# A change to a kernel

A Trainium2 kernel in Tile for eight cores. Each change is traced through the code before it is run; then its result is given, and at the end why.

## The inputs

From the reference program:

~~~python
kernel_name = 'mk_adaln_d1_jaxref_r8_930825'
~~~

The reference program's inputs, by name, type and shape, before any split over the cores:

~~~text
L0_attn_hidden_states: bfloat16 [1, 1024, 512]
L0_attn_wq: bfloat16 [512, 512]
L0_attn_bq: bfloat16 [512]
L0_attn_wk: bfloat16 [512, 512]
L0_attn_bk: bfloat16 [512]
L0_attn_wv: bfloat16 [512, 512]
L0_attn_bv: bfloat16 [512]
L0_attn_wl: bfloat16 [512, 512]
L0_attn_bl: bfloat16 [512]
L0_ffn_gate: bfloat16 [8, 16]
L0_ffn_kernel: bfloat16 [512, 512]
L0_ffn_bias: bfloat16 [512]
L0_ffn_lora_A: bfloat16 [16, 32, 512]
L0_ffn_lora_B: bfloat16 [16, 512, 32]
L0_ffn_lora_A_shared: bfloat16 [32, 512]
L0_ffn_lora_B_shared: bfloat16 [512, 32]
L0_c: bfloat16 [1, 512]
L0_wmod: bfloat16 [512, 3072]
~~~

## The kernel

This version passes the check below.

~~~python
from contextlib import ExitStack
from concourse import bass, mybir, libnrt
from concourse.libnrt import CoreAddress, get_dma_mask_from_physical, logical_to_physical_core_id
BF = mybir.dt.bfloat16
F32 = mybir.dt.float32
ALU = mybir.AluOpType
ACTF = mybir.ActivationFunctionType
AX = mybir.AxisListType
GROUPS = [list(range(8))]
MESH = ("core_a", "core_b", "hbm")
def input_shard_spec():
    return {
        "L0_attn_hidden_states": (None, MESH, None),
        "L0_ffn_gate": (MESH, None),
        "L0_wmod": (None, MESH),
    }
def kernel(tc, ins, outs):
    ins = {k: v[tuple(slice(None) for _ in v.shape)] for k, v in ins.items()}
    with ExitStack() as stack:
        sb = stack.enter_context(tc.sbuf_pool(name="sb", bufs=1))
        banks = {b: stack.enter_context(tc.psum_pool(name="bank" + b, bufs=1)) for b in "ABCDEFGH"}
        stack.enter_context(tc.manual_schedule())
        body(tc, ins, outs[0], sb, banks)
def body(tc, ins, out, sb, banks):
    nc = tc.nc
    V, S, G, PE, SP = nc.vector, nc.scalar, nc.gpsimd, nc.tensor, nc.sync
    qd = [slice(r * 32, (r + 1) * 32) for r in range(4)]
    def t(shape, dt, name):
        return sb.tile(shape, dt, name=name)
    def psum(bank, shape, dt, name):
        return banks[bank].tile(shape, dt, name=name, tag=bank)
    one = nc.const_aps.tensor(1.0, [128, 512], BF)
    S.preload_act_table_set("natural_log_exp_and_others")
    x = t([128, 512], BF, "x")
    c4 = t([128, 4], BF, "c4")
    wm = t([128, 4, 384], BF, "wm")
    w = {n: [t([128, 2, 512], BF, f"w{n}{h}") for h in range(2)] for n in "kqv"}
    kern = t([128, 4, 512], BF, "kern")
    la = t([128, 4, 512], BF, "la")
    lb = t([128, 64, 32], BF, "lb")
    lbs = t([64, 16, 32], BF, "lbs")
    gbc = t([128, 16], BF, "gbc")
    ash = t([128, 512], BF, "ash")
    bcat = t([128, 512], BF, "bcat")
    brow = t([128, 512], BF, "brow")
    def load_w(n, h):
        src = ins["L0_attn_w" + n].rearrange("(c p) i -> p c i", p=128)
        return SP.dma_start(out=w[n][h][:], in_=src[:, 2 * h:2 * h + 2])
    SP.dma_start(out=c4[:], in_=ins["L0_c"][0].rearrange("(p k) -> p k", p=128))
    SP.dma_start(out=wm[:], in_=ins["L0_wmod"].rearrange("(p k) c -> p k c", p=128))
    SP.dma_start(out=gbc[:], in_=ins["L0_ffn_gate"].to_broadcast([128, 16]))
    SP.dma_start(out=x[:], in_=ins["L0_attn_hidden_states"][0])
    load_w("k", 0)
    load_w("k", 1)
    load_w("q", 0)
    V.memset(brow[:], 0.0)
    for i, n in enumerate("kqv"):
        SP.dma_start(out=brow[i:i + 1, :], in_=ins["L0_attn_b" + n][None, :])
    wps = psum("F", [128, 256], F32, "wps")
    def fill(n):
        for _ in range(n):
            PE.matmul(wps[:], one[:, 0:128], one[:, 0:256], start=True, stop=True)
    fill(15)
    ident = t([128, 128], BF, "ident")
    G.memset(ident[:], 0.0)
    G.affine_select(out=ident[:], in_=ident[:], compare_op=ALU.not_equal, fill=1.0, base=0,
                    pattern=[[-1, 128]], channel_multiplier=1)
    qp = t([128, 32, 32], BF, "qp")
    kp = t([128, 32, 32], BF, "kp")
    nmean = t([128, 128], BF, "nmean")
    s4 = t([128, 4, 32], BF, "s4")
    eps = t([128, 1], F32, "eps")
    i32 = t([128, 32], F32, "i32")
    i8 = t([128, 8], F32, "i8")
    m4 = t([128, 4], F32, "m4")
    m16 = t([128, 16], F32, "m16")
    vbd0 = t([128, 2304], BF, "vbd")
    vbd = vbd0[:].rearrange("p (s r t) -> p s r t", s=32, r=4)
    kbd0 = t([128, 4096], BF, "kbd")
    kbd = kbd0[:].rearrange("p (s r t) -> p s r t", s=32, r=4)
    V.memset(s4[:], 0.0)
    V.memset(eps[:], 1e-5)
    V.memset(kp[:, :, 16:32], 0.0)
    V.tensor_reduce(i32[:], ident[:].rearrange("p (r q) -> p q r", q=32), AX.X, ALU.add)
    V.tensor_reduce(m4[:], ident[:].rearrange("p (r q) -> p r q", q=32), AX.X, ALU.add)
    V.tensor_reduce(m16[:], ident[:].rearrange("p (n g) -> p n g", g=8), AX.X, ALU.add)
    V.tensor_reduce(i8[:], ident[:].rearrange("p (n g) -> p g n", g=8), AX.X, ALU.add)
    V.memset(bcat[64:128], 0.0)
    V.memset(ash[:], 0.0)
    e4 = t([128, 4], F32, "e4")
    S.activation(e4[:], c4[:], ACTF.Exp, scale=-1.0)
    V.tensor_scalar(e4[:], e4[:], 1.0, None, ALU.add)
    V.reciprocal(e4[:], e4[:])
    V.tensor_tensor(e4[:], e4[:], c4[:], ALU.mult)
    V.tensor_copy(s4[:, :, 0], e4[:])
    V.tensor_tensor(s4[:, :, 1], e4[:], s4[:, :, 0], ALU.subtract)
    S.activation(vbd0[:, 0:2048].rearrange("p (a b) -> p a b", b=512), one.unsqueeze(1).to_broadcast([128, 4, 512]), ACTF.Copy, scale=0.0)
    S.activation(vbd0[:, 2048:2304], one[:, 0:256], ACTF.Copy, scale=0.0)
    V.memset(qp[:, :, 16:32], 0.0)
    V.memset(nmean[:], 0.0)
    pv = t([128, 2], BF, "pv")
    V.memset(pv[64:128], 0.0)
    V.memset(pv[64:65, 0:1], 1.0)
    pn = t([128, 4], F32, "pn")
    pg = t([128, 1], F32, "pg")
    tmp = t([128, 4, 4], F32, "tmp")
    tmp2 = t([128, 16], F32, "tmp2")
    V.tensor_tensor(tmp[:], gbc[:].rearrange("p (k n) -> p k n", n=4), m4[:].unsqueeze(1).to_broadcast([128, 4, 4]), ALU.mult)
    V.tensor_tensor(tmp2[:], gbc[:], m16[:], ALU.mult)
    V.tensor_reduce(pn[:], tmp[:], AX.X, ALU.add)
    V.tensor_reduce(pg[:], tmp2[:], AX.X, ALU.add)
    mrow_p = psum("A", [96, 128], F32, "mrow_p")
    for k in range(4):
        for c in range(3):
            PE.matmul(mrow_p[c * 32:(c + 1) * 32], s4[:, k], wm[:, k, c * 128:(c + 1) * 128], start=k == 0, stop=k == 3,
                      skip_group_check=True)
    mrow = t([67, 128], BF, "mrow")
    mrow_i = S.activation(mrow[:], mrow_p[0:67], ACTF.Identity, bias=i32[0:67, 2:3])
    fill(3)
    mall = t([67, 8, 128], BF, "mall")
    def stats(src, name, mid=None):
        st = t([128, 6], F32, "st" + name)
        mv = t([128, 2], F32, "mv" + name)
        rstd = t([128, 1], F32, "rstd" + name)
        V.bn_stats(st[:], src)
        V.bn_aggr(mv[:], st[:])
        S.activation(rstd[:], mv[:, 1:2], ACTF.Ln, bias=eps[:])
        S.activation(rstd[:], rstd[:], ACTF.Exp, scale=-0.5)
        return mv, rstd
    with tc.collective(replica_groups=GROUPS, shared_outs=[mall[:]], sems=1) as cc:
        (rs,) = cc.sems
        inc = cc.remote_dma_broadcast_einops(mall[:], mrow[:], remote_sem=rs, repeat="R p c -> S p R c")
        mv1, rstd1 = stats(x[:], "1")
        cc.wait_inc(rs, inc, acquire=[mall[:]])
    G.memset(kbd0[:].bitcast(F32), 0.0)
    for r in range(4):
        G.memset(vbd[qd[r], :, r, 16], 1.0)
    sync = mybir.DependencyInfo(mybir.DependencyClass.Sync, mybir.DependencyReason.DATA)
    dma = load_w("q", 1)
    tc.add_manual_dep(dma.ins, mrow_i.ins.name, sync, reason="let the exchange go first")
    load_w("v", 0)
    load_w("v", 1)
    SP.dma_start(out=lbs[32:64], in_=ins["L0_ffn_lora_B_shared"].rearrange("(p j) r -> p j r", j=16))
    SP.dma_start(out=kern[:], in_=ins["L0_ffn_kernel"].rearrange("(k p) o -> p k o", p=128))
    SP.dma_start(out=lb[:], in_=ins["L0_ffn_lora_B"].rearrange("n (g o) r -> (n g) o r", g=8))
    SP.dma_start(out=bcat[64:65, :], in_=ins["L0_ffn_bias"][None, :])
    SP.dma_start(out=ash[0:32, :], in_=ins["L0_ffn_lora_A_shared"])
    SP.dma_start(out=la[:], in_=ins["L0_ffn_lora_A"].rearrange("n r i -> (n r) i").rearrange("(k p) i -> p k i", p=128))
    gsel = t([128, 4, 32], BF, "gsel")
    gsel2 = t([128, 8], BF, "gsel2")
    xh = t([128, 512], BF, "xh")
    sel = t([96, 3, 3], BF, "sel")
    d32 = ident[0:96, 0:96].rearrange("p (c q) -> p c q", q=32)
    V.tensor_tensor(sel[:, 2], d32[:, :, 0], d32[:, :, 1], ALU.add)
    for i in range(2):
        V.tensor_tensor(sel[:, i], sel[:, 2], d32[:, :, 2], ALU.add)
    V.tensor_copy(sel[:, 0, 0:1], sel[:, 2, 0:1])
    V.tensor_copy(sel[:, 1, 2:3], sel[:, 2, 2:3])
    gcol = t([128, 128], BF, "gcol")
    V.memset(gcol[:], 0.0)
    V.tensor_scalar(xh[:], x[:], mv1[:, 0:1], rstd1[:], ALU.subtract, ALU.mult)
    wT = {n: t([128, 4, 512], BF, "wT" + n) for n in "kqv"}
    def transpose_w(n, half, bank, kcs=(0, 1, 2, 3)):
        tp = psum(bank, [128, len(kcs), 2, 128], BF, "tp")
        for i, kc in enumerate(kcs):
            for o in range(2):
                PE.transpose(tp[:, i, o], w[n][half][:, o, kc * 128:(kc + 1) * 128], ident[:])
        dst = wT[n][:].rearrange("p k (h f) -> p k h f", h=2)[:, kcs[0]:kcs[-1] + 1, half]
        return lambda copy, ks=slice(0, len(kcs)): copy(dst[:, ks], tp[:, ks].rearrange("p k o f -> p k (o f)"))
    transpose_w("k", 0, "B")(S.copy)
    fill(2)
    transpose_w("k", 1, "C", (0, 1))(V.tensor_copy)
    transpose_w("k", 1, "D", (2, 3))(S.copy)
    xt_p = [psum("E", [128, 3, 128], BF, "xt_p"), psum("G", [128, 1, 128], BF, "xt_p")]
    for k in range(4):
        PE.transpose(xt_p[k // 3][:, k % 3], xh[:, k * 128:(k + 1) * 128], ident[:])
    cols_p = psum("A", [128, 9], F32, "cols_p")
    cols = t([128, 24], F32, "cols")
    def columns(dst, rs):
        for r in rs:
            PE.matmul(dst[:, 3 * r:3 * r + 3], mall[:, r], sel[0:67, {1: 0, 2: 1}.get(r % 4, 2)], start=True, stop=True)
    columns(cols_p, (0, 1, 2))
    V.tensor_copy(cols[:, 0:9], cols_p[:])
    def swap(ap):
        return ap.rearrange("p (c r g) -> p r c g", c=4, r=4)
    def natural(ap):
        return ap.rearrange("p (r c g) -> p r c g", c=4, r=4)
    class Half:
        def __init__(self, n, h, bank):
            self.n, self.cs = n, slice(h * 256, (h + 1) * 256)
            self.p = psum(bank, [128, 256], F32, f"p{n}{h}")
            PE.matmul(self.p[:], ident[:, "kqv".index(n):"kqv".index(n) + 1].to_broadcast([128, 128]), brow[:, self.cs],
                      start=True, stop=False)
        def run(self, lhs, kcs=(0, 1, 3, 2), last=True):
            for kc in kcs:
                PE.matmul(self.p[:], lhs[:, kc], wT[self.n][:, kc, self.cs], start=False, stop=last and kc == kcs[-1])
    hT = t([128, 4, 128], BF, "hT")
    for k in (0, 1, 2):
        V.tensor_scalar(swap(hT[:, k]), natural(xt_p[k // 3][:, k % 3]), cols[:, 4 + k:5 + k], cols[:, k:k + 1], ALU.mult, ALU.add)
    for k in (3,):
        S.activation(swap(hT[:, k]), natural(xt_p[k // 3][:, k % 3]), ACTF.Identity, scale=cols[:, 4 + k:5 + k], bias=cols[:, k:k + 1])
    for k in range(3):
        G.tensor_scalar(gsel[:, k], i32[:], pn[:, k:k + 1], None, ALU.mult)
    transpose_w("q", 0, "B")(S.copy)
    kh = [Half("k", 0, "C"), Half("k", 1, "D")]
    cols2_p = psum("A", [128, 24], F32, "cols2_p")
    columns(cols2_p, (3, 4, 5, 6, 7))
    sg = t([128, 2, 4], F32, "sg")
    ag = t([128, 2, 4], F32, "ag")
    colb = t([128, 4, 2], BF, "colb")
    graw = cols[:].rearrange("p (j k) -> p j k", k=4)[:, 2:6:3]
    V.tensor_copy(cols[:, 9:24], cols2_p[:, 9:24])
    V.tensor_scalar(sg[:], graw, 0.0, 0.5, ALU.is_ge, ALU.subtract)
    V.scalar_tensor_tensor(ag[:], graw, -1.0, graw, ALU.mult, ALU.max)
    V.tensor_copy(colb[:].rearrange("p k j -> p j k"), cols[:, 12:20].rearrange("p (j k) -> p j k", k=4))
    V.scalar_tensor_tensor(gcol[:, 0:8].rearrange("p (j k) -> p j k", k=4), ag[:], 0.25, sg[:], ALU.max, ALU.mult)
    def heads(tile, h):
        return tile[:, h * 16:(h + 1) * 16, 0:16]
    def evac_heads(dst, half, h):
        S.copy(heads(dst, h), half.p[:].rearrange("p (h d) -> p h d", d=16))
    def block_transpose(dst, src, h):
        V.transpose(dst[:, :, h * 16:(h + 1) * 16].rearrange("p s h -> p h s"), src[:, h * 16:(h + 1) * 16])
    kT = t([128, 32, 32], BF, "kT")
    qT = t([128, 32, 32], BF, "qT")
    grow = t([128, 128], BF, "grow")
    def words(ap):
        return ap.bitcast(mybir.dt.uint32)
    def block_diagonal(eng, r, ts=slice(0, 32)):
        eng.tensor_copy(words(kbd[qd[r], :, r, ts]), words(kT[qd[r], :, ts]))
    qh = [Half("q", 0, "H"), None]
    for h in range(2):
        kh[h].run(hT)
        evac_heads(kp, kh[h], h)
        block_transpose(kT, kp, h)
    transpose_w("q", 1, "E", (0, 1))(S.copy)
    transpose_w("q", 1, "G", (2, 3))(S.copy)
    block_diagonal(V, 0)
    qh[1] = Half("q", 1, "B")
    qh[0].run(hT)
    evac_heads(qp, qh[0], 0)
    block_transpose(qT, qp, 0)
    for h in range(2):
        for r in (1, 2, 3):
            block_diagonal(G, r, slice(h * 16, (h + 1) * 16))
    G.tensor_scalar(gsel[:, 3], i32[:], pn[:, 3:4], None, ALU.mult)
    G.tensor_scalar(gsel2[:], i8[:], pg[:], None, ALU.mult)
    grow_p = psum("A", [128, 128], BF, "grow_p")
    PE.transpose(grow_p[:], gcol[:], ident[:])
    evv0 = transpose_w("v", 0, "C", (0, 1))
    qh[1].run(hT)
    S.activation(grow[:], grow_p[:], ACTF.Copy, scale=2.0)
    evv0(S.copy)
    evac_heads(qp, qh[1], 1)
    evv0 = transpose_w("v", 0, "E", (2, 3))
    block_transpose(qT, qp, 1)
    def gate_rows(j, bank):
        gp = psum(bank, [128, 512], F32, "gp")
        for k in range(4):
            jk = j * 4 + k
            PE.matmul(gp[:, k * 128:(k + 1) * 128], ident[:, jk:jk + 1].to_broadcast([128, 128]), grow[:], start=True, stop=True)
        gt = t([128, 512], BF, f"gate{j}")
        return gt, lambda: S.copy(gt[:], gp[:])
    gb, evgb = gate_rows(1, "A")
    evv1 = transpose_w("v", 1, "D")
    evv0(S.copy)
    evgb()
    evv1(V.tensor_copy)
    kg = t([128, 4, 512], BF, "kg")
    vs = t([128, 16, 32], BF, "vs")
    vh = [Half("v", 0, "G"), None]
    vh[0].run(hT, (0, 1), last=False)
    scs = []
    for b in range(2):
        sc = psum("HB"[b], [128, 4, 4, 32], F32, "sc")
        for a in range(4):
            for c in range(4):
                s32 = c * 8 + b * 4 + a
                PE.matmul(sc[c * 32:(c + 1) * 32, a], qT[:, s32], kbd[:, s32], start=a == 0, stop=False,
                          skip_group_check=True)
        scs.append(sc)
    nms = []
    for b in range(2):
        nm = t([128, 16], BF, f"nm{b}")
        V.tensor_reduce(nm[:], scs[b][:].rearrange("p a r t -> p (a r) t"), AX.X, ALU.max, negate=True)
        nms.append(nm)
    Ps = []
    def softmax_exp(b):
        PE.matmul(scs[b][:].rearrange("p a r t -> p (a r) t"), ident[:], nms[b][:].unsqueeze(2).to_broadcast([128, 16, 32]),
                  start=False, stop=True, skip_group_check=True)
        P = t([128, 16, 32], BF, f"P{b}")
        S.activation(P[:], scs[b][:].rearrange("p a r t -> p (a r) t"), ACTF.Exp, scale=0.25)
        Ps.append(P)
    bT_p = psum("E", [128, 16, 8], F32, "bT_p")
    for g in range(16):
        PE.matmul(bT_p[:, g], lb[:, 4 * g:4 * g + 4], gsel2[:], start=True, stop=True)
    vh[0].run(hT, (3, 2))
    S.copy(vs[:, :, 0:16], vh[0].p[:].rearrange("p (t d) -> p d t", d=16))
    vh[1] = Half("v", 1, "C")
    softmax_exp(0)
    vh[1].run(hT)
    S.copy(vs[:, :, 16:32], vh[1].p[:].rearrange("p (t d) -> p d t", d=16))
    softmax_exp(1)
    V.transpose(bcat[32:64, :].rearrange("r (p j) -> r j p", j=16), lbs[32:64])
    aT = t([128, 4, 128], BF, "aT")
    V.memset(aT[:, :, 64:128], 0.0)
    PT = [t([128, 4, 128], BF, f"PT{b}") for b in range(2)]
    PT_p = [psum("GC"[b], [128, 4, 128], BF, "PT_p") for b in range(2)]
    def transpose_P(b):
        for a in range(4):
            PE.transpose(PT_p[b][:, a], Ps[b][:, 4 * a:4 * a + 4].rearrange("p r t -> p (r t)"), ident[:])
    zu_p = psum("D", [2, 512], F32, "zu_p")
    def zu_part(ks):
        for k in ks:
            PE.matmul(zu_p[:], colb[:, k], kg[:, k], start=k == 0, stop=False)
    def value_blocks(eng, r):
        eng.tensor_copy(words(vbd[qd[r], :, r, 0:16]), words(vT[qd[r]]))
    vT = t([128, 32, 16], BF, "vT")
    V.transpose(vT[:].rearrange("p s d -> p d s"), vs[:])
    for k in range(4):
        G.tensor_tensor(kg[:, k], kern[:, k], gb[:], ALU.mult)
        if k == 2:
            value_blocks(G, 2)
    transpose_P(0)
    S.copy(PT[0][:], PT_p[0][:])
    zu_part((0,))
    ga, evga = gate_rows(0, "A")
    transpose_P(1)
    for r in (0, 1):
        value_blocks(V, r)
    S.copy(vbd[qd[3], :, 3, 0:16], vT[qd[3]])
    V.tensor_copy(PT[1][:], PT_p[1][:])
    bv = bcat[0:32, :].rearrange("r (og g c) -> r c g og", og=8, c=4)
    for c in range(4):
        S.copy(bv[:, c], bT_p[qd[c]])
    G.tensor_tensor(bcat[:], bcat[:], gb[:], ALU.mult)
    cps = []
    for b in range(2):
        cp = psum("HB"[b], [128, 4, 4, 17], F32, "cp")
        for a in range(4):
            for c in range(4):
                s32 = c * 8 + b * 4 + a
                PE.matmul(cp[qd[c], :, a], PT[b][:, a, qd[c]], vbd[:, s32, :, 0:17], start=True, stop=True,
                          skip_group_check=True)
        cps.append(cp)
    aT_p = psum("C", [128, 4, 64], F32, "aT_p")
    for k in range(4):
        ks = slice(k * 128, (k + 1) * 128)
        for c in range(4):
            PE.matmul(aT_p[:, k, 0:32], la[:, c, ks], gsel[:, c], start=c == 0, stop=c == 3)
        PE.matmul(aT_p[:, k, 32:64], ash[:, ks], ident[:, 0:32], start=True, stop=True)
    S.copy(aT[:, :, 0:64], aT_p[:])
    evga()
    zu_part((1, 2))
    p_p = psum("G", [128, 2], F32, "p_p")
    for k in range(4):
        PE.matmul(p_p[:], aT[:, k], colb[:, k], start=k == 0, stop=k == 3)
    S.copy(pv[0:64], p_p[0:64])
    zu_part((3,))
    PE.matmul(zu_p[:], pv[:], bcat[:], start=False, stop=True)
    S.copy(bcat[64:66], zu_p[:])
    xz_p = psum("C", [128, 512], F32, "xz_p")
    PE.matmul(xz_p[:], ident[:], x[:], start=True, stop=False)
    xt2 = psum("A", [128, 4, 128], F32, "xt2")
    def to_columns(src, last):
        for k in range(4):
            PE.matmul(xt2[:, k], src[:, k * 128:(k + 1) * 128], ident[:], start=not last and k == 0,
                      stop=last, skip_group_check=True)
    to_columns(x, False)
    fill(3)
    cx = t([128, 16, 32], BF, "cx")
    for b in range(2):
        ri = t([128, 4, 4], F32, f"ri{b}")
        V.reciprocal(ri[:], cps[b][:, :, :, 16])
        V.tensor_tensor(cx[:].rearrange("p d (r g) -> p r g d", r=4)[:, :, b * 4:(b + 1) * 4], cps[b][:, :, :, 0:16],
                        ri[:].unsqueeze(3).to_broadcast([128, 4, 4, 16]), ALU.mult)
    cT = t([128, 32, 16], BF, "cT")
    V.transpose(cT[:].rearrange("p h d -> p d h"), cx[:])
    cg = t([128, 512], BF, "cg")
    x2 = t([128, 512], BF, "x2")
    V.tensor_tensor(cg[:], cT[:].rearrange("p h d -> p (h d)"), ga[:], ALU.mult)
    V.tensor_tensor(x2[:], cg[:], x[:], ALU.add)
    x2T = t([128, 4, 128], BF, "x2T")
    to_columns(cg, True)
    PE.matmul(xz_p[:], ident[:, 64:65].to_broadcast([128, 128]), bcat[:], start=False, stop=True)
    fill(2)
    for k in range(4):
        S.activation(x2T[:, k], xt2[:, k], ACTF.Copy, scale=cols[:, 16 + k:17 + k])
    mv2, rstd2 = stats(x2[:], "2")
    V.tensor_scalar(nmean[:, 65:66], mv2[:, 0:1], -1.0, None, ALU.mult)
    x2z = t([128, 512], F32, "x2z")
    V.tensor_tensor(x2z[:], cg[:], xz_p[:], ALU.add)
    yA_p = psum("H", [128, 128], F32, "yA_p")
    yA = t([128, 128], BF, "yA")
    mine = [t([128, 256], BF, f"mine{h}") for h in range(2)]
    halves = [slice(0, 256), slice(256, 512)]
    f_ps = [psum("EG"[h], [128, 256], F32, "f_p") for h in range(2)]
    for k in range(4):
        PE.matmul(yA_p[:], aT[:, k], x2T[:, k], start=k == 0, stop=False)
        for f_p, cs in zip(f_ps, halves):
            PE.matmul(f_p[:], x2T[:, k], kg[:, k, cs], start=k == 0, stop=False)
    PE.matmul(yA_p[:], nmean[:], ident[:], start=False, stop=True)
    S.copy(yA[:], yA_p[:])
    for h, (f_p, cs) in enumerate(zip(f_ps, halves)):
        PE.matmul(f_p[:], yA[:], bcat[:, cs], start=False, stop=True)
        V.scalar_tensor_tensor(mine[h][:], f_p[:], rstd2[:], x2z[:, cs], ALU.mult, ALU.add)
    gather = [kbd0[:, h * 2048:h * 2048 + 1792].rearrange("p (r f) -> p r f", r=7) for h in range(2)]
    pieces = [(0, slice(0, 32)), (0, slice(32, 64)), (0, slice(64, 128)), (1, slice(0, 64)), (1, slice(64, 128))]
    with tc.collective(replica_groups=GROUPS, shared_outs=gather, sems=len(pieces)) as cc:
        for arm in tc.SwitchCoreId(engines=[mybir.EngineType.Pool], n=128):
            rank = arm.logical % 8
            phys = [logical_to_physical_core_id(arm.logical - rank + r, 0) for r in range(8)]
            masks = [0] + [get_dma_mask_from_physical(phys[r], phys[0]) for r in range(1, 8)]
            if rank == 0:
                cc.wait_entry_barrier(synchronizes=gather)
                for (h, q), sem in zip(pieces, cc.sems):
                    cc.wait_inc(sem, sum(m.bit_count() for m in masks), acquire=[gather[h][q]])
            else:
                peer = CoreAddress.from_physical(phys[0])
                for (h, q), sem in zip(pieces, cc.sems):
                    cc.remote_dma(gather[h][q, rank - 1], mine[h][q], remote_sem=sem, pid=peer.pnc,
                                  routing_id=peer.rid, dma_engine_mask=masks[rank])
    dst = out[0, 128:, :].rearrange("(r p) f -> p r f", p=128)
    for h in range(2):
        S.dma_start(out=out[0, 0:128, h * 256:(h + 1) * 256], in_=mine[h][:])
    for h, q in pieces:
        SP.dma_start(out=dst[q, :, h * 256:(h + 1) * 256], in_=gather[h][q])
~~~

## The check

Each version is built for the chip and then run in the instruction-level simulator with its race detector on. The run must end, and the outputs must be finite and agree with the reference within bounds. A version can fail by a data race, a semaphore race, a deadlock, NaN or inf, wrong values, a read of memory that it has not written, or a refusal by the build. The simulator fills memory that was never written with NaN and refuses most reads of bytes that still belong to an earlier tile. Tile gives a tile its slot at its first write; tiles of one tag take their slots in the order in which the code first writes them, while other ready work may be reordered; a deadlock over slots is found when the kernel is built.

## Change 1, to the kernel above

~~~diff
--- before.py
+++ after.py
@@ -67,7 +67,6 @@
                     pattern=[[-1, 128]], channel_multiplier=1)
     qp = t([128, 32, 32], BF, "qp")
     kp = t([128, 32, 32], BF, "kp")
-    nmean = t([128, 128], BF, "nmean")
     s4 = t([128, 4, 32], BF, "s4")
     eps = t([128, 1], F32, "eps")
     i32 = t([128, 32], F32, "i32")
@@ -97,7 +96,6 @@
     S.activation(vbd0[:, 0:2048].rearrange("p (a b) -> p a b", b=512), one.unsqueeze(1).to_broadcast([128, 4, 512]), ACTF.Copy, scale=0.0)
     S.activation(vbd0[:, 2048:2304], one[:, 0:256], ACTF.Copy, scale=0.0)
     V.memset(qp[:, :, 16:32], 0.0)
-    V.memset(nmean[:], 0.0)
     pv = t([128, 2], BF, "pv")
     V.memset(pv[64:128], 0.0)
     V.memset(pv[64:65, 0:1], 1.0)
@@ -293,6 +291,9 @@
     bT_p = psum("E", [128, 16, 8], F32, "bT_p")
     for g in range(16):
         PE.matmul(bT_p[:, g], lb[:, 4 * g:4 * g + 4], gsel2[:], start=True, stop=True)
+    bv = bcat[0:32, :].rearrange("r (og g c) -> r c g og", og=8, c=4)
+    for c in (0, 1):
+        S.copy(bv[:, c], bT_p[qd[c]])
     vh[0].run(hT, (3, 2))
     S.copy(vs[:, :, 0:16], vh[0].p[:].rearrange("p (t d) -> p d t", d=16))
     vh[1] = Half("v", 1, "C")
@@ -301,8 +302,12 @@
     S.copy(vs[:, :, 16:32], vh[1].p[:].rearrange("p (t d) -> p d t", d=16))
     softmax_exp(1)
     V.transpose(bcat[32:64, :].rearrange("r (p j) -> r j p", j=16), lbs[32:64])
-    aT = t([128, 4, 128], BF, "aT")
-    V.memset(aT[:, :, 64:128], 0.0)
+    for c in (2, 3):
+        V.tensor_copy(bv[:, c], bT_p[qd[c]])
+    aT = t([128, 4, 64], BF, "aT")
+    aTs = t([128, 4, 128], BF, "aTs")
+    V.memset(aTs[:, :, 64:128], 0.0)
+    V.memset(aTs[:, :, 65:66], -1.0 / 512)
     PT = [t([128, 4, 128], BF, f"PT{b}") for b in range(2)]
     PT_p = [psum("GC"[b], [128, 4, 128], BF, "PT_p") for b in range(2)]
     def transpose_P(b):
@@ -311,28 +316,34 @@
     zu_p = psum("D", [2, 512], F32, "zu_p")
     def zu_part(ks):
         for k in ks:
-            PE.matmul(zu_p[:], colb[:, k], kg[:, k], start=k == 0, stop=False)
+            PE.matmul(zu_p[:], colb[:, k], kern[:, k], start=k == 0, stop=False)
     def value_blocks(eng, r):
         eng.tensor_copy(words(vbd[qd[r], :, r, 0:16]), words(vT[qd[r]]))
     vT = t([128, 32, 16], BF, "vT")
     V.transpose(vT[:].rearrange("p s d -> p d s"), vs[:])
     for k in range(4):
-        G.tensor_tensor(kg[:, k], kern[:, k], gb[:], ALU.mult)
+        G.scalar_tensor_tensor(kg[:, k], kern[:, k], cols[:, 16 + k:17 + k], gb[:], ALU.mult, ALU.mult)
         if k == 2:
             value_blocks(G, 2)
     transpose_P(0)
     S.copy(PT[0][:], PT_p[0][:])
-    zu_part((0,))
-    ga, evga = gate_rows(0, "A")
+    aT_p = psum("A", [128, 4, 64], F32, "aT_p")
+    for k in range(4):
+        ks = slice(k * 128, (k + 1) * 128)
+        for c in range(4):
+            PE.matmul(aT_p[:, k, 0:32], la[:, c, ks], gsel[:, c], start=c == 0, stop=c == 3)
+        PE.matmul(aT_p[:, k, 32:64], ash[:, ks], ident[:, 0:32], start=True, stop=True)
     transpose_P(1)
-    for r in (0, 1):
+    S.copy(aT[:], aT_p[:])
+    for r in (0, 1, 3):
         value_blocks(V, r)
-    S.copy(vbd[qd[3], :, 3, 0:16], vT[qd[3]])
-    V.tensor_copy(PT[1][:], PT_p[1][:])
-    bv = bcat[0:32, :].rearrange("r (og g c) -> r c g og", og=8, c=4)
-    for c in range(4):
-        S.copy(bv[:, c], bT_p[qd[c]])
-    G.tensor_tensor(bcat[:], bcat[:], gb[:], ALU.mult)
+    S.copy(PT[1][:], PT_p[1][:])
+    V.tensor_tensor(aTs[:, :, 0:64], aT_p[:], cols[:, 16:20].unsqueeze(2).to_broadcast([128, 4, 64]), ALU.mult)
+    zu_part((0, 1))
+    p_p = psum("G", [64, 2], F32, "p_p")
+    for k in range(4):
+        PE.matmul(p_p[:], aT[:, k], colb[:, k], start=k == 0, stop=k == 3)
+    S.copy(pv[0:64], p_p[:])
     cps = []
     for b in range(2):
         cp = psum("HB"[b], [128, 4, 4, 17], F32, "cp")
@@ -342,23 +353,13 @@
                 PE.matmul(cp[qd[c], :, a], PT[b][:, a, qd[c]], vbd[:, s32, :, 0:17], start=True, stop=True,
                           skip_group_check=True)
         cps.append(cp)
-    aT_p = psum("C", [128, 4, 64], F32, "aT_p")
-    for k in range(4):
-        ks = slice(k * 128, (k + 1) * 128)
-        for c in range(4):
-            PE.matmul(aT_p[:, k, 0:32], la[:, c, ks], gsel[:, c], start=c == 0, stop=c == 3)
-        PE.matmul(aT_p[:, k, 32:64], ash[:, ks], ident[:, 0:32], start=True, stop=True)
-    S.copy(aT[:, :, 0:64], aT_p[:])
+    zu_part((2, 3))
+    PE.matmul(zu_p[:], pv[:], bcat[:], start=False, stop=True)
+    ga, evga = gate_rows(0, "C")
+    S.copy(bcat[64:66], zu_p[:])
     evga()
-    zu_part((1, 2))
-    p_p = psum("G", [128, 2], F32, "p_p")
-    for k in range(4):
-        PE.matmul(p_p[:], aT[:, k], colb[:, k], start=k == 0, stop=k == 3)
-    S.copy(pv[0:64], p_p[0:64])
-    zu_part((3,))
-    PE.matmul(zu_p[:], pv[:], bcat[:], start=False, stop=True)
-    S.copy(bcat[64:66], zu_p[:])
-    xz_p = psum("C", [128, 512], F32, "xz_p")
+    G.tensor_tensor(bcat[:], bcat[:], gb[:], ALU.mult)
+    xz_p = psum("D", [128, 512], F32, "xz_p")
     PE.matmul(xz_p[:], ident[:], x[:], start=True, stop=False)
     xt2 = psum("A", [128, 4, 128], F32, "xt2")
     def to_columns(src, last):
@@ -366,7 +367,7 @@
             PE.matmul(xt2[:, k], src[:, k * 128:(k + 1) * 128], ident[:], start=not last and k == 0,
                       stop=last, skip_group_check=True)
     to_columns(x, False)
-    fill(3)
+    fill(1)
     cx = t([128, 16, 32], BF, "cx")
     for b in range(2):
         ri = t([128, 4, 4], F32, f"ri{b}")
@@ -383,10 +384,9 @@
     to_columns(cg, True)
     PE.matmul(xz_p[:], ident[:, 64:65].to_broadcast([128, 128]), bcat[:], start=False, stop=True)
     fill(2)
-    for k in range(4):
-        S.activation(x2T[:, k], xt2[:, k], ACTF.Copy, scale=cols[:, 16 + k:17 + k])
+    for k in (0, 2):
+        S.copy(x2T[:, k:k + 2], xt2[:, k:k + 2])
     mv2, rstd2 = stats(x2[:], "2")
-    V.tensor_scalar(nmean[:, 65:66], mv2[:, 0:1], -1.0, None, ALU.mult)
     x2z = t([128, 512], F32, "x2z")
     V.tensor_tensor(x2z[:], cg[:], xz_p[:], ALU.add)
     yA_p = psum("H", [128, 128], F32, "yA_p")
@@ -395,10 +395,9 @@
     halves = [slice(0, 256), slice(256, 512)]
     f_ps = [psum("EG"[h], [128, 256], F32, "f_p") for h in range(2)]
     for k in range(4):
-        PE.matmul(yA_p[:], aT[:, k], x2T[:, k], start=k == 0, stop=False)
+        PE.matmul(yA_p[:], aTs[:, k], x2T[:, k], start=k == 0, stop=k == 3)
         for f_p, cs in zip(f_ps, halves):
             PE.matmul(f_p[:], x2T[:, k], kg[:, k, cs], start=k == 0, stop=False)
-    PE.matmul(yA_p[:], nmean[:], ident[:], start=False, stop=True)
     S.copy(yA[:], yA_p[:])
     for h, (f_p, cs) in enumerate(zip(f_ps, halves)):
         PE.matmul(f_p[:], yA[:], bcat[:, cs], start=False, stop=True)
~~~

### Trace

**Step 1. The hunks in order.**
- `nmean` and its memset go.
- `bv` moves up. S copies c = 0, 1 and V copies c = 2, 3, both from `bT_p` (bank E).
- `aT` shrinks to [128,4,64]. A new `aTs` [128,4,128] gets a zero tail and -1/512 in column 65.
- `zu_part` reads `kern`. `kg` becomes `kern * cols[16+k] * gb` through `G.scalar_tensor_tensor`.
- `aT_p` moves from bank C to A and comes earlier. The gate 0 tile moves from A to C and comes later.
- `value_blocks` r = 3 goes to V. The `PT[1]` copy goes to S.
- `p_p` becomes [64,2] and comes earlier.
- The `bcat` gating on G moves after the zu copy. `xz_p` moves from C to D.
- `fill(3)` becomes `fill(1)`. `x2T` is copied unscaled in two copies.
- `yA_p` uses `aTs` and loses the `nmean` matmul.

**Step 2. Is any removed name still used?** `nmean` had three uses: the memset, the `tensor_scalar` into column 65, and the last matmul of `yA_p`. All three are gone. `mv2` is now unused apart from its production in `stats`. The group on `yA_p` now closes with `stop=k == 3`, so no group stays open.

**Step 3. Slots of the PSUM tags (one buffer per bank).**
- A: `grow_p`, `gp`(1), `aT_p`, `xt2`. `evgb()` reads `gp`(1) before the first `aT_p` matmul. `S.copy(aT[:], aT_p[:])` and the V multiply into `aTs` both precede `to_columns(x, False)`.
- C: `vh[1].p`, `PT_p[1]`, `gp`(0). `vs` reads the first before the transposes, and `S.copy(PT[1][:], PT_p[1][:])` precedes `gate_rows(0, "C")`. Nothing follows `gp`(0) in C.
- D: `tp`, `zu_p`, `xz_p`. `S.copy(bcat[64:66], zu_p[:])` precedes the first `xz_p` matmul.
- G: `vh[0].p`, `PT_p[0]`, `p_p`, `f_ps[1]`. Each reader comes before the next writer.
- E: `tp`, `bT_p`, `f_ps[0]`. The reads of `bT_p` now come even earlier.

No tile's last access lies after its successor's first write, so there is no slot cycle.

**Step 4. Can the queues wait on each other?** After the second transposes, PE runs zu 0 and 1, `p_p`, the sixteen-by-two cp matmuls, zu 2 and 3, the `pv` matmul, gate 0 and `xz_p`. S runs `aT`, `PT[1]`, `pv`, zu, gate 0. `pv` needs `p_p`, which needs `aT`, which needs `aT_p`: each lies earlier in the code. The first cp matmul of b = 0 needs `PT[0]` and `vbd`; G writes `vbd` r = 2 at k = 2 and V writes r = 0, 1, 3. G's last `bcat` multiply waits for the zu copy on S, and no step leading to that copy needs anything later on G. All edges point forward.

**Step 5. Two engines on one bank.** `aT_p` is read by S and by V, and `bT_p` by S (quadrants 0, 1) and by V (quadrants 2, 3). The Trainium skill's PSUM page says that even two reads of one bank and quadrant collide. Here both reads of `aT_p` are of one tile, and Tile serializes same-bank accesses of two engines within a tensor. For `bT_p` the quadrants differ as well. This closes without any hand-written wait.

**Step 6. Are the shapes of `bv` right, and who else writes `bcat`?** 512 = 8·16·4, so `bv[:, c]` is [32,16,8], and `bT_p[qd[c]]` is [32,16,8]. For c = 3, input partitions 96:128 go to output partitions 0:32; V has one PSUM input and one SBUF output. The S and V writes name different c, so different bytes. `V.transpose` writes rows 32:64 and the bias DMA row 64. The first reader of the full tile is now the `pv` matmul, and rows 0:128 are all written by then: 0:32 by four copies, 32:64 by the transpose, 64:128 by the memset and the DMA.

**Step 7. Is z, u still gated exactly once?** Before, `kg` held kern·gb and `bcat` was gated before the `pv` matmul. Now `zu_part` sums `colb·kern`, and `pv` multiplies ungated `bcat`, so `zu_p` is ungated throughout. It is copied to rows 64:66, and then `G.tensor_tensor(bcat[:], bcat[:], gb[:], ALU.mult)` gates all 128 rows. The in-place write follows PE's read of `bcat`, and the two later readers (`ident[:, 64:65]` with `bcat`, and `yA` with `bcat`) come after it. Bias enters z once, through `pv[64,0] = 1`, and u gets 0 there. One gate each.

**Step 8. Is the scale applied exactly once?** `cols[:, 16+k]` is the scale that the old `x2T` carried. Now `x2T` is plain and `kg` carries scale·gb, so f is x2·(scale·kern·gb), as before. For the low-rank path, `aTs[:, :, 0:64]` is `aT_p` times `cols[:, 16:20]`, broadcast over 64 columns. Index k agrees in both. `p_p` must use unscaled `aT`, since `colb` already contains shift and scale, and it does.

**Step 9. The mean row.** Column 65 of `aTs` is -1/512 in each of four k and 128 partitions. Row 65 of `yA_p` is therefore -(sum of 512 values of x2)/512 = -mean. 1/512 is a power of two, exact in bf16. It multiplies `bcat[65]`, the gated u; row 64 is zero in `yA`, so z comes only from `xz_p`. The second memset follows the zeroing one on the same engine over the same tile, so Tile orders the overlap. Columns 66:128 stay zero, and 0:64 come from the multiply.

**Step 10. Accumulation bits.** `aT_p` opens a group per k and region, each finished before the next opens, so the clearing of the bank by a later start leaves finished data alone. `zu_p` opens at k = 0 and closes with `pv`; in between PE starts groups only in G, H and B. `gp`(0) is in C. `p_p` writes 64 partitions and `S.copy(pv[0:64], p_p[:])` reads those 64.

**Step 11. Legality of new operands.** `G.scalar_tensor_tensor` has SBUF operands only: `kern`, an fp32 [128,1] scalar and `gb`. The Trainium skill does not say that this operation is barred on GpSimd; whether the builder accepts it is not visible in these lines, though V uses the same call form. `cols` 16 to 19 are written by V from `cols2_p` long before. The V multiply takes one PSUM input and one SBUF input, within the limit of one from PSUM. For r = 3, `vbd` starts at 54·2 = 108 bytes with a row step of 144 bytes, both multiples of 4, so the uint32 view holds; element 16, set by G's memset, lies outside it.

**Step 12. The rest.** `S.copy(x2T[:, k:k + 2], ...)` for k = 0 and 2 covers all four blocks. Space grows by 256 bytes per partition (1024 added, 512 and 256 removed). The exchange of pieces at the end is untouched.

**Step 13. Weighing.** No certain fault emerged. The riskiest new access is the late in-place gating of `bcat`, closed by its place between the zu copy and the `ident[:, 64:65]` matmul under Tile's tracking. What remains is whether the builder takes the new GpSimd operation, and a small change of bf16 rounding. The forecast is a pass.

Verdict before the run: it passes the check (chance of passing: 86 in 100).

### Result

The version was refused by the build.

~~~text
ValueError: I-522: Engine Pool is invalid for TensorScalarPtr instruction. Must be DVE. A scalar_tensor_tensor runs only on the Vector engine (DVE), and the compiler refuses the program. Use nc.vector.scalar_tensor_tensor
~~~

## Trying a fix

The message says that engine Pool is invalid for a TensorScalarPtr instruction made by scalar_tensor_tensor, which runs only on the Vector engine. Change 1 replaced `G.tensor_tensor(kg[:, k], kern[:, k], gb[:], ALU.mult)` by `G.scalar_tensor_tensor`, and `G` is `nc.gpsimd`. Step 11 left open whether the builder accepts it; the run settles that it does not. No value or wait is at fault. The repair must keep the product `kern * cols[16+k] * gb` in `kg`, since `x2T` is now unscaled. Issuing the same call from `V` does so with the rounding the change intended; two Pool operations would add a bf16 rounding. Every other `scalar_tensor_tensor` is on `V`, and the remaining `G` calls are kinds that the passing version already issues there.

~~~diff
--- before.py
+++ after.py
@@ -323,5 +323,5 @@
     V.transpose(vT[:].rearrange("p s d -> p d s"), vs[:])
     for k in range(4):
-        G.scalar_tensor_tensor(kg[:, k], kern[:, k], cols[:, 16 + k:17 + k], gb[:], ALU.mult, ALU.mult)
+        V.scalar_tensor_tensor(kg[:, k], kern[:, k], cols[:, 16 + k:17 + k], gb[:], ALU.mult, ALU.mult)
         if k == 2:
             value_blocks(G, 2)
~~~

The call form already builds on `V` for `ag`, and all operands are in SBUF. On `V` the four products follow the transpose into `vT` and need `kern`, `cols` and `gb`, all produced by earlier code, so no queue cycle appears. `value_blocks(G, 2)` still waits only for `vT`. No tile or byte is added. The build stopped early, so a fault in the moved banks, the late `bcat` gating or the values could still show; the trace found none. A pass is likely. Chance of passing: 87 in 100.

The patched version passed the check.

The run confirms that moving the call to `V` removes the refusal and that the whole passes; no chip ran it, and no hunk was tested alone. The patch cures the fault for the check. It gives up forming `kg` on GpSimd: `value_blocks(V, r)` now queues behind four products. `G.tensor_scalar` then `G.tensor_tensor` was another candidate, which was not run. The sentence that two Pool operations would add a bf16 rounding is too wide: an fp32 intermediate adds none. "still waits only for `vT`" is false: the zero fill of `vbd0` on `S` must also precede it.

## Why change 1 failed

The deciding rule comes from the build's own message: the fused form belongs to the Vector engine. A per-partition scalar alone is not barred on Pool, since `G.tensor_scalar(gsel[:, k], i32[:], pn[:, k:k + 1], None, ALU.mult)` stands in passing code. Before the change these lines were safe because `kg` came from a plain `G.tensor_tensor`, and the scale was applied on `S` while `x2T` was copied out of PSUM.

On a chip. The build refuses this version, so no program exists and nothing reaches a chip.

The trace in hindsight. Step 11 stopped short. It checked the operands and left the builder's answer open, with only "V uses the same call form" as support; step 13 then forecast a pass, which was false. The same form on another engine says nothing about Pool. The printed code gave a warning: compute calls on GpSimd there are `memset`, `affine_select`, `tensor_scalar`, `tensor_tensor` and `tensor_copy`, while every other `scalar_tensor_tensor` is on `V`. The call was a new pairing of engine and operation, so step 13 should have ranked it above the `bcat` gating instead of leaving it as a remainder. The patched version passed with that late gating and the moved banks in place.

The recounted figures hold: 256 bytes of net growth, 108 and 144 bytes for the r = 3 block.

To carry over. When a change fuses a scalar multiply and a tensor multiply into `scalar_tensor_tensor`, check the issuing engine before its operands: the build takes it on the Vector engine only, even though GpSimd accepts `tensor_scalar` and `tensor_tensor` separately.
